# A change to a kernel

A Trainium2 kernel in Tile. Each change is traced through the code before it is run; then its result is given, and at the end why.

## The inputs

From the reference program:

~~~python
kernel_name = 'mk_adj_resnorm_d4_adj_256_2de995'
~~~

The reference program's inputs, by name, type and shape:

~~~text
x: float32 [3327, 256]
adj: int32 [3327, 3327]
L0_gnn_W_src_w: float32 [256, 256]
L0_gnn_W_src_b: float32 [256]
L0_gnn_W_tgt_w: float32 [256, 256]
L0_gnn_W_tgt_b: float32 [256]
L0_gnn_a_w: float32 [256]
L1_gnn_W: float32 [256, 256]
L1_gnn_a: float32 [512]
L2_gnn_W_fc: float32 [256, 256]
L2_gnn_b_fc: float32 [256]
L2_gnn_w_att: float32 [512]
L2_gnn_b_att: float32 []
L3_gnn_t: float32 []
L3_gnn_W1: float32 [4, 256, 64]
L3_gnn_a1: float32 [4, 128]
L3_gnn_W2: float32 [4, 256, 64]
L3_gnn_a2: float32 [4, 128]
~~~

## The kernel

This version passes the check below. Parts that the changes do not touch are left out, as marked.

~~~python
from contextlib import ExitStack
import concourse.bass as bass
import concourse.tile as tile
from concourse import mybir
from concourse.masks import make_identity
from concourse._compat import with_exitstack
F32 = mybir.dt.float32
BF16 = mybir.dt.bfloat16
I32 = mybir.dt.int32
U32 = mybir.dt.uint32
U16 = mybir.dt.uint16
AF = mybir.ActivationFunctionType
ALU = mybir.AluOpType
AX = mybir.AxisListType
PSUM = bass.MemoryType.PSUM
DRAM = bass.MemoryType.DRAM
P = 128
BANK = 512
SLOPE = 0.2
# ... lines 20 to 26 stand in the diff
LEVELS = {
    4: (56, 38, 34, 30),
    6: (56, 39, 36, 33, 31, 28),
    7: (56, 40, 37, 35, 32, 30, 28),
    9: (56, 40, 37, 35, 33, 32, 30, 29, 27),
# ... lines 32 to 38 stand in the diff
    tc: tile.TileContext,
    x: bass.AP,
    x_t: bass.AP,
    adj: bass.AP,
    adj_t: bass.AP,
    w_src_t: bass.AP,
    b_src: bass.AP,
    w_tgt_t: bass.AP,
    b_tgt: bass.AP,
# ... lines 48 to 59 left out
):
    nc = tc.nc
    n, dim = x.shape
    nt = -(-n // P)
    kc = dim // P
# ... lines 65 to 67 left out
    def rows_of(it):
        return min(P, n - it * P)
    ctx.enter_context(nc.allow_non_contiguous_dma(reason="biases as columns, weights by heads"))
    const = ctx.enter_context(tc.tile_pool(name="const", bufs=1))
    nodes = ctx.enter_context(tc.tile_pool(name="nodes", bufs=1))
    small = ctx.enter_context(tc.tile_pool(name="small", bufs=4))
    dram = ctx.enter_context(tc.tile_pool(name="dram", bufs=1, space=DRAM))
    ident = const.tile([P, P], F32, name="ident")
# ... lines 76 to 92 left out
    def copy_rows(engine, dst, src):
        rows = dst.shape[0]
        whole = rows // 16 * 16
        for lo, hi in ((0, whole), (whole, rows)):
            if lo < hi:
                engine.dma_start(dst[lo:hi], src[lo:hi])
# ... lines 99 to 102 left out
    def load_row(work, src, name, tag=None):
        size = src.shape[0]
# ... lines 105 to 118 left out
            t = work.tile([P, dim], F32, tag="spread", name="dots", bufs=4)
# ... lines 120 to 124 left out
        pn = rows_of(it)
# ... lines 126 to 165 left out
    def residual_norm(work, dst, acc, total, skip, pn):
        inv = small.tile([P, 1], F32, tag="inv", name="inv")
        nc.vector.reciprocal(inv[:pn], total[:pn])
        y = work.tile([P, dim], F32, tag="spread", name="y")
        nc.vector.scalar_tensor_tensor(
            y[:pn], acc, inv[:pn], skip, op0=ALU.mult, op1=ALU.add
        )
        norm(dst, y[:pn], pn)
    sizes = [nt // 4 + (b < nt % 4) for b in range(4)]
# ... lines 175 to 183 stand in the diff
        mv = small.tile([P, len(block), 2], F32, tag="mvs", name="mvs")
        if rows_of(block[-1]) < P:
            nc.vector.memset(mv, 1.0)
        for s, it in enumerate(block):
            pn = rows_of(it)
# ... lines 189 to 201 left out
        for s, it in enumerate(block):
# ... lines 203 to 210 left out
    def sparse0(lost):
        GROUP, TURNS, LEAD, SPREAD = 4, 22, 8, 8
        starts = [sum(SETS[:s]) for s in range(len(SETS))]
        with ExitStack() as s0:
            const0 = s0.enter_context(tc.tile_pool(name="s_const", bufs=1))
# ... lines 216 to 222 stand in the diff
                        mybir.EngineType.PE, mybir.EngineType.DVE, mybir.EngineType.Activation,
                        mybir.EngineType.Pool,
                    }
                )
            )
            w_tgt = const0.tile([P, kc, ROW], F32, name="w_tgt0")
            nc.sync.dma_start(w_tgt[:, :, :dim], w_tgt_t.rearrange("(c p) f -> p c f", p=P))
            nc.vector.memset(w_tgt[:, :, dim:], 0.0)
            a_row = load_row(const0, a_w, "a_row")
# ... lines 232 to 241 stand in the diff
                nc.vector.tensor_reduce(w_tgt[:, c, dim : dim + 1], t, axis=AX.X, op=ALU.add)
            nc.vector.tensor_scalar_mul(
                w_tgt[:, :, dim], w_tgt[:, :, dim], SLOPE
# ... lines 245 to 276 stand in the diff
                return own_d[s][at0 : at0 + P, :]
            def columns_of(it):
                pn = rows_of(it)
# ... lines 280 to 282 left out
            def project(p, xt, pn, weight, bias=None):
# ... lines 284 to 288 left out
                if bias is not None:
                    nc.tensor.matmul(
                        p[:pn, : weight.shape[2]], ones[:1, :pn], bias, start=False, stop=True
                    )
            def targets(it):
                xt, pn = columns_of(it)
                row = io0.tile([P, ROW], F32, tag="row", name="row", bufs=3)
                if pn < P:
                    nc.vector.memset(row, 0.0)
                pt = ps0.tile([P, BANK], F32, tag="acc", name="pt")
                project(pt, xt, pn, w_tgt, bt_row)
# ... lines 300 to 318 stand in the diff
                for s, size in enumerate(SETS)
            ]
# ... lines 321 to 393 stand in the diff
                            nc.vector.match_replace(
# ... lines 395 to 437 stand in the diff
                    )
                nc.vector.tensor_copy(ranks_i[:, :size], ranks[:, :size])
                placed[s] = ranks_i, payloads
                if s == 0:
                    permute(size, ranks, ranks_i, payloads)
                yield
            def permute(size, ranks, ranks_i, payloads):
                at = io0.tile([P, 2, max(SETS)], F32, tag="places", name="places", bufs=1)
                tile_i, tile_f, row_f = ranks_i[:, :size], at[:, 0, :size], at[:, 1, :size]
                nc.vector.tensor_scalar(
                    tile_i, tile_i, 7, None, op0=ALU.logical_shift_right
                )
                nc.vector.tensor_copy(tile_f, tile_i)
# ... lines 451 to 473 stand in the diff
                        pick[:, :size, None].to_broadcast([P, size, KMAX + 2]), op=ALU.mult,
                    )
                    nc.tensor.matmul(
                        sorted_ps[:, :cols], unit, moving.rearrange("p t k -> p (t k)"),
                        start=(t == 0), stop=(t == size - 1),
                    )
                lst = io0.tile([P, max(SETS), KMAX + 2], U32, tag="lst", name="lst")
# ... lines 481 to 484 left out
            def write_list(s, t):
                ranks_i, payloads = placed[s]
# ... lines 487 to 497 left out
            pens = {}
# ... lines 499 to 506 left out
            def cuts_of(kt):
                ends = list(range(0, kt, GROUP)) + [kt]
# ... lines 509 to 515 left out
            def gather_own(s, t):
                entry = held[s, t] = {"g": {}}
                lst = entry["lst"] = listed[s][:, t, :]
                own = entry["own"] = io0.tile([P, OWN], F32, tag="own", name="own_of", bufs=4)
# ... lines 520 to 523 left out
            def gather(q):
# ... lines 525 to 527 left out
                entry = held[s, t]
                g = gath.tile([P, GROUP, ROW], F32, tag=f"g{(q + SHIFT) % TURNS}", name="g")
                for k in range(k0, k1):
                    nc.gpsimd.indirect_dma_start(
                        out=g[:, k - k0, :], out_offset=None, in_=table_d[:, :],
                        in_offset=bass.IndirectOffsetOnAxis(
                            ap=entry["lst"][:, k : k + 1], axis=0
                        ),
                    )
                    if k % 2 and between:
                        between.pop(0)()
# ... lines 539 to 590 stand in the diff
                nc.vector.tensor_reduce(
                    top, sc[:, : kt + 1], axis=AX.X, op=ALU.max, negate=True
                )
                total = entry["total"] = io0.tile([P, 1], F32, tag="total", name="total", bufs=3)
                w = entry["w"] = io0.tile([P, KMAX + 1], F32, tag="w0", name="w0", bufs=3)
                nc.scalar.activation(
                    w[:, : kt + 1], sc[:, : kt + 1], AF.Exp, bias=top, accum_out=total
                )
            def combine(s, t, i):
                entry = held[s, t]
                kt, w = places[s, t], entry["w"]
                k0, k1 = cuts_of(kt)[i]
                g = entry["g"][k0]
                def scale(rows, k):
                    nc.scalar.activation(rows, rows, AF.Copy, scale=w[:, k : k + 1])
                def add_up(dst, rows, start=False, stop=False):
# ... lines 607 to 613 stand in the diff
                acc, m = entry["acc"], k1 - k0
                pairs = [g[:, k : k + 2, :dim] for k in range(0, m - 1, 2)]
                if i == 0:
                    for x, rows in enumerate(pairs):
                        add_up(acc, rows, start=x == 0)
                    add_up(acc[:, 0, :], own_row)
                else:
                    if m % 2:
                        add_up(acc[:, 1, :], g[:, m - 1, :dim])
                    for x, rows in enumerate(pairs):
                        add_up(acc, rows, stop=k1 == kt and x == len(pairs) - 1)
            def add_input(s, t):
                entry = held[s, t]
                inv = io0.tile([P, 1], F32, tag="inv0", name="inv0")
# ... lines 628 to 634 stand in the diff
                    y, entry["acc"][:, 1, :], inv, y, op0=ALU.mult, op1=ALU.add
                )
            def put_back(s, t):
                entry = held.pop((s, t))
                nc.gpsimd.indirect_dma_start(
                    out=sums_d[s][:, :],
                    out_offset=bass.IndirectOffsetOnAxis(
                        ap=entry["lst"][:, KMAX : KMAX + 1], axis=0
# ... lines 643 to 654 left out
            def settle(s):
# ... lines 656 to 667 left out
                size = SETS[s]
# ... lines 669 to 684 left out
            columns1 = const0.tile([P, EARLY], F32, name="columns1")
            rows1 = []
            turned1 = {}
            def load_next():
                nc.sync.dma_start(w1[:, :, :dim], l1_w_t.rearrange("(c p) f -> p c f", p=P))
                for v in (l1_a[dim:], l1_a[:dim]):
                    t = io0.tile([P, dim], F32, tag="minus", name="row1")
                    nc.sync.dma_start(
# ... lines 693 to 701 stand in the diff
                    nc.vector.tensor_mul(t, w1[:, c, :dim], rows1[x])
                    nc.vector.tensor_reduce(
# ... lines 704 to 710 stand in the diff
                    )
# ... lines 712 to 718 stand in the diff
                nc.scalar.activation(f[:, dim : dim + 1], last, AF.Exp)
                nc.scalar.activation(f[:, dim + 1 : dim + 2], last, AF.Exp, scale=SLOPE - 1.0)
                nc.scalar.activation(
                    columns1[:, it : it + 1], p[:, dim + 1 :], AF.Exp, scale=1.0 - SLOPE
                )
                nc.scalar.activation(f[:, :dim], p[:, :dim], AF.Copy, scale=f[:, dim : dim + 1])
                at0 = it * P
# ... lines 726 to 737 stand in the diff
            nc.vector.memset(none, 0.0)
            nc.vector.memset(none[:, dim : dim + 1], -FAR)
            nc.scalar.dma_start(table_d[0:1, :], none)
            first = neighbours(0)
# ... lines 742 to 747 stand in the diff
            ends, begins = {}, {}
            for q, (key, k0, k1) in enumerate(parts):
                if k1 == places[key]:
                    ends[q] = key
                if k0 == 0 and key[1] == 0:
                    begins[key[0]] = q
# ... lines 754 to 767 left out
            for q, key in ends.items():
                count = len(cuts_of(places[key]))
# ... lines 770 to 778 left out
            at = begins[len(SETS) - 1]
            at_step(at - 12, load_next)
            at_step(at - 6, dots_next, 0)
            at_step(at - 4, dots_next, 1)
            for s in range(len(SETS) - 1):
                for it in range(starts[s], starts[s] + SETS[s]):
                    at_step(at, turn_next, it)
                    at_step(at + 2, project_next, it)
                    at += 2
                if s == len(SETS) - 3:
# ... lines 789 to 795 stand in the diff
                at_step(at, read_lists, s)
                at -= SETS[s] // 2 + 1
# ... lines 798 to 804 stand in the diff
            done = 0
            for q in range(len(parts)):
                left = [(d, c) for d, c in owed.items() if d >= q]
                goal = max((-(-(c - done) // (d - q + 1)) for d, c in left), default=0)
                for _ in range(goal):
                    while next(ahead[0], ahead) is ahead:
                        ahead.pop(0)
# ... lines 812 to 819 left out
                if q in ends:
                    weights(*ends[q])
            for q in sorted(due):
                for what in due[q]:
                    what()
# ... lines 825 to 830 stand in the diff
                for _ in range(4):
                    yield
# ... lines 833 to 839 left out
    def dense0():
        with ExitStack() as l0:
            work = l0.enter_context(tc.tile_pool(name="work0", bufs=2))
            proj0 = l0.enter_context(tc.tile_pool(name="proj0", bufs=1))
            proj = proj0.tile([P, nt, dim], F32, name="proj")
            const0 = l0.enter_context(tc.tile_pool(name="const0", bufs=1))
            big0 = l0.enter_context(tc.tile_pool(name="big0", bufs=1))
            io0 = l0.enter_context(tc.tile_pool(name="io0", bufs=2))
            relus = l0.enter_context(tc.tile_pool(name="relus", bufs=8))
            ps_sc = l0.enter_context(tc.tile_pool(name="ps_sc", bufs=2, space=PSUM))
            ps0 = l0.enter_context(tc.tile_pool(name="ps0", bufs=1, space=PSUM))
            w_src = load_weight(work, w_src_t, 0, "w_src")
# ... lines 852 to 871 left out
                    pg = ps_sc.tile([P, BANK], F32, tag="sc", name="pg")
# ... lines 873 to 885 left out
                    pg = ps_sc.tile([P, BANK], F32, tag="sc", name="pr")
# ... lines 887 to 902 left out
            def finish0(it, z):
# ... lines 904 to 911 left out
                acc = ps0.tile([P, dim], F32, tag="acc", name="acc0")
# ... lines 913 to 916 left out
            for it in range(nt):
# ... lines 918 to 937 left out
                for lo, hi in zip(cuts, cuts[1:]):
                    width = hi - lo
                    adj_i = io0.tile([P, widest], I32, tag="adj", name="adj_i")
# ... lines 941 to 946 left out
                    sc = ps_sc.tile([P, width_sc], F32, tag="sc", name="sc")
# ... lines 948 to 959 left out
                    for q in range(G):
                        groups = [g for g in range(P // G) if g * G + q < pn]
                        for c in range(kc):
                            rs = []
                            for g in groups:
                                i = g * G + q
                                r = relus.tile([P, widest], F32, tag="relu", name="relu")
                                if turn % 8 in (1, 4, 6):
                                    nc.scalar.activation(
                                        r[:, :width], tgt_t[:, c, lo:hi], AF.Relu,
                                        bias=src[:, c, i : i + 1],
# ... lines 971 to 998 left out
    def layers(rs, early=0, rest=None):
        work = rs.enter_context(tc.tile_pool(name="work", bufs=2))
        feats = rs.enter_context(tc.tile_pool(name="feats", bufs=1))
        rates = rs.enter_context(tc.tile_pool(name="rates", bufs=1))
        edges = rs.enter_context(tc.tile_pool(name="edges", bufs=3))
        turn_p = rs.enter_context(tc.tile_pool(name="turn_p", bufs=1))
        ps = rs.enter_context(tc.tile_pool(name="ps", bufs=1, space=PSUM))
        spare = [0]
        def bank(i):
            return ps.tile([P, BANK], F32, tag=f"b{i}", name=f"acc{i}")
# ... lines 1009 to 1078 left out
                row = work.tile([P, P], F32, tag="spread", name="rate_rows", bufs=4)
# ... lines 1080 to 1101 left out
        def adjacent(j, b, first=False):
# ... lines 1103 to 1105 left out
            at = edges.tile([P, wide], BF16, tag="at", name="at")
# ... lines 1107 to 1142 left out
        def work_off(steps=1):
# ... lines 1144 to 1185 left out
                    inv = small.tile([P, 1], F32, tag="inv", name="inv")
# ... lines 1187 to 1228 left out
                o = turn_p.tile([P, pairs, wide], F32, tag="ht", name="o")
# ... lines 1230 to 1326 left out
                both = work.tile([P, 2, 2 * P], F32, tag="spread", name="both", bufs=4)
# ... lines 1328 to 1364 left out
            def load(t):
                nc.sync.dma_start(t[:, :, :dim], w.rearrange("(c p) f -> p c f", p=P))
                return load_row(work, row_src, "src", "spread"), load_row(work, row_dst, "dst", "spread")
            return load
        def load_heads(w, a):
            def load(t):
                for k in range(kc):
                    nc.sync.dma_start(
                        t[:, k, :dim].rearrange("p (h d) -> p h d", h=heads),
                        w[:, k * P : (k + 1) * P, :].rearrange("h p d -> p h d"),
                    )
                rows = []
                for s, name in enumerate(("src", "dst")):
                    r = work.tile([P, dim], F32, tag="spread", name=name, bufs=4)
                    nc.sync.dma_start(
                        r.rearrange("p (h d) -> p h d", h=heads),
                        bass.AP(
                            tensor=a.tensor, offset=a.offset + s * hd,
                            ap=[[0, P], [2 * hd, heads], [1, hd]],
                        ),
                    )
                    rows.append(r)
                return rows
# ... lines 1388 to 1402 left out
        for b, block in enumerate(blocks):
# ... lines 1404 to 1443 left out
    lost = nodes.tile([P, 2 * nt], F32, name="lost")
# ... lines 1445 to 1448 left out
    with ExitStack() as fs:
        ps_f = fs.enter_context(tc.tile_pool(name="ps_f", bufs=1, space=PSUM))
# ... lines 1451 to 1454 left out
        marks = ps_f.tile([1, 1], F32, name="marks")
        nc.tensor.matmul(marks, most[:, 0:1], most[:, 1:2], start=True, stop=True)
        marks_i = small.tile([1, 1], I32, tag="marks", name="marks_i")
# ... lines 1458 to 1509 left out
~~~

## The check

Each version is built for the chip and then run in the instruction-level simulator with its race detector on. The run must end, and the outputs must be finite and agree with the reference within bounds. A version can fail by a data race, a semaphore race, a deadlock, NaN or inf, wrong values, a read of memory that it has not written, or a refusal by the build. The simulator fills memory that was never written with NaN and refuses most reads of bytes that still belong to an earlier tile. Tile gives a tile its slot at its first write; tiles of one tag take their slots in the order in which the code first writes them, while other ready work may be reordered; a deadlock over slots is found when the kernel is built. The race detector takes semaphore waits and drains, with what follows from them, as order. Queue order serves between TensorE's matmuls and transposes, except in the row-tile case below; on another engine it does not order a compute instruction's write after an earlier compute instruction's read, whatever the distance. It also counts as data races, when nothing orders them, two engines on one PSUM bank and 32-partition quadrant, reads included; two matmuls from different row tiles of one tiling mode into one bank and quadrant; and two Pool instructions in which different Q7 cores both read or both write the same 16 partitions, the cores being counted from each operand's start partition. A wait on an engine's compute instruction covers its earlier compute instructions. Most reads of SBUF or PSUM bytes last written under another tensor's name are refused, padding included.

## Change 1, to the kernel above

~~~diff
--- before.py
+++ after.py
@@ -20,7 +20,6 @@
 EPS = 1e-5
 BIG = 1e30
 KMAX = 56
-CHUNK = 104
 FIRST = 3
 BASE = 4096
 SETS = (4, 7, 9, 6)
@@ -32,7 +31,9 @@
 }
 FAR = 1e6
 ROW = 260
-OWN = 772
+AT_X = 260
+AT_TGT = 516
+OWN = 776
 @with_exitstack
 def gat_stack(
     ctx: ExitStack,
@@ -175,9 +176,7 @@
     firsts = [sum(sizes[:b]) for b in range(4)]
     blocks = [list(range(f, f + s)) for f, s in zip(firsts, sizes)]
     wide = max(sizes) * P
-    assert nt % 2 == 0
-    halves = [(0, nt // 2 * P), (nt // 2 * P, n)]
-    wider = max(max(SETS), nt // 2) * P
+    banks_n = [(lo, min(n, lo + BANK)) for lo in range(0, n, BANK)]
     def cols_of(block):
         return block[0] * P, min(n, (block[-1] + 1) * P)
     def norms(block, ys):
@@ -216,7 +215,6 @@
             io0 = s0.enter_context(tc.tile_pool(name="s_io", bufs=2))
             gath = s0.enter_context(tc.tile_pool(name="gath", bufs=1))
             ps0 = s0.enter_context(tc.tile_pool(name="s_ps", bufs=2, space=PSUM))
-            assert max(SETS) * P <= 3 * BANK
             s0.enter_context(
                 tc.manual_schedule(
                     engines={
@@ -232,10 +230,12 @@
             bt_row = const0.tile([1, ROW], F32, name="bt_row")
             nc.vector.memset(bt_row, 0.0)
             nc.sync.dma_start(bt_row[:, :dim], b_tgt[None])
-            w_src = const0.tile([P, kc, dim], F32, name="w_src0")
-            nc.scalar.dma_start(w_src, w_src_t.rearrange("(c p) f -> p c f", p=P))
-            bs_row = const0.tile([1, dim], F32, name="bs_row")
-            nc.sync.dma_start(bs_row, b_src[None])
+            w_src = const0.tile([P, kc, dim + 1], F32, name="w_src0")
+            nc.scalar.dma_start(w_src[:, :, :dim], w_src_t.rearrange("(c p) f -> p c f", p=P))
+            nc.vector.memset(w_src[:, :, dim:], 0.0)
+            bs_row = const0.tile([1, dim + 1], F32, name="bs_row")
+            nc.vector.memset(bs_row[:, dim:], BIG)
+            nc.sync.dma_start(bs_row[:, :dim], b_src[None])
             for c in range(kc):
                 t = io0.tile([P, dim], F32, tag="minus", name="dots0")
                 nc.vector.tensor_mul(t, w_tgt[:, c, :dim], a_row)
@@ -245,32 +245,65 @@
             )
             ones = const0.tile([P, P], F32, name="ones")
             nc.vector.memset(ones, 1.0)
-            off_diag = const0.tile([P, P], F32, name="off_diag")
-            nc.vector.tensor_scalar(off_diag, ident, -1.0, 1.0, op0=ALU.mult, op1=ALU.add)
-            rev = const0.tile([P, nt * P], U16, name="rev")
-            for lo, hi in halves:
-                hi = -(-hi // P) * P
-                rev_i = io0.tile([P, nt * P // 2], I32, tag="adj_i", name="rev_i")
-                nc.gpsimd.iota(
-                    rev_i[:, : hi - lo], pattern=[[1, hi - lo]], base=BASE + lo,
-                    channel_multiplier=0,
-                )
-                nc.vector.tensor_copy(rev[:, lo:hi], rev_i[:, : hi - lo])
+            a_ps = ps0.tile([P, BANK], F32, tag="a", name="a_ps", bufs=1)
+            nc.scalar.mul(a_ps[:, :dim], a_row, 1.0 - SLOPE)
+            nc.scalar.copy(a_ps[:, dim : dim + 1], ones[:, :1])
+            raised = const0.tile([P, P], BF16, name="raised")
+            nc.vector.tensor_scalar_mul(raised, ident, float(BASE))
+            minus_one = const0.tile([P, P], BF16, name="minus_one")
+            nc.vector.tensor_scalar_mul(minus_one, ident, -1.0)
+            PIECE = 2 * BANK
+            pieces = [(lo, min(n, lo + PIECE)) for lo in range(0, n, PIECE)]
+            code = const0.tile([65, BANK], BF16, name="code")
+            nc.vector.memset(code, 0.0)
+            nc.vector.memset(code[64:65, :], 1.0)
+            for row, pattern in ((0, [[16, BANK // 16], [0, 16]]), (32, [[0, BANK // 16], [1, 16]])):
+                digit = io0.tile([P, PIECE], I32, tag="adj_i", name="digit", bufs=3)
+                nc.gpsimd.iota(digit[:33, :BANK], pattern=pattern, base=0, channel_multiplier=0)
+                nc.vector.tensor_copy(code[row : row + 1, :], digit[row : row + 1, :BANK])
+            leads = const0.tile([65, len(banks_n), P], BF16, name="leads")
+            nc.vector.memset(leads, 1.0)
+            for b, (lo, _) in enumerate(banks_n):
+                nc.vector.memset(leads[64:65, b, :], float(lo))
+            upto = const0.tile([P, P], F32, name="upto")
+            digit = io0.tile([P, PIECE], I32, tag="adj_i", name="digit", bufs=3)
+            nc.gpsimd.iota(digit[:, :P], pattern=[[1, P]], base=0, channel_multiplier=0)
+            nc.vector.tensor_copy(upto, digit[:, :P])
             own_i = const0.tile([P, nt], U32, name="own_i")
             for s, size in enumerate(SETS):
                 nc.gpsimd.iota(
                     own_i[:, starts[s] : starts[s] + size], pattern=[[P, size]], base=0,
                     channel_multiplier=1,
                 )
-            own_f = const0.tile([P, nt], F32, name="own_f")
-            nc.vector.tensor_copy(own_f, own_i)
+            marks = const0.tile([P, nt, 2], F32, name="own_marks")
+            nc.vector.tensor_copy(marks[:, :, 0], own_i)
+            minus_own = const0.tile([P, nt], F32, name="minus_own")
+            nc.vector.tensor_scalar_mul(minus_own, own_i, -1.0)
+            diag_i = const0.tile([P, nt], I32, name="diag_i")
+            nc.vector.memset(diag_i, 0)
+            for lo, hi in ((0, n // P), (n // P, nt)):
+                if lo < hi:
+                    nc.scalar.dma_start(
+                        diag_i[: min(P, n - lo * P), lo:hi],
+                        bass.AP(
+                            tensor=adj.tensor, offset=adj.offset + lo * P * (n + 1),
+                            ap=[[n + 1, min(P, n - lo * P)], [P * (n + 1), hi - lo]],
+                        ),
+                    )
+            nc.vector.tensor_copy(marks[:, :, 1], diag_i)
+            counts = const0.tile([P, nt, len(pieces) + 2], F32, name="counts")
+            nc.vector.memset(counts, 0.0)
+            nc.vector.tensor_scalar(
+                counts[:, :, len(pieces)], marks[:, :, 1], -1.0, -float(KMAX),
+                op0=ALU.mult, op1=ALU.add,
+            )
             x_t_p = x_t.rearrange("(c p) n -> p c n", p=P)
             own_d = []
             for s, size in enumerate(SETS):
                 lo, hi = starts[s] * P, min(n, (starts[s] + size) * P)
                 own_d.append(dram.tile([size * P, OWN], F32, name=f"own{s}_d"))
                 if s == 0:
-                    copy_rows(nc.gpsimd, own_d[s][: hi - lo, dim : 2 * dim], x[lo:hi, :])
+                    copy_rows(nc.gpsimd, own_d[s][: hi - lo, AT_X : AT_X + dim], x[lo:hi, :])
             def own_rows(it):
                 s = max(s for s in range(len(SETS)) if starts[s] <= it)
                 at0 = (it - starts[s]) * P
@@ -300,19 +333,20 @@
                 yield
                 nc.scalar.copy(row[:pn], pt[:pn, :ROW])
                 nc.scalar.dma_start(table_d[1 + it * P : 1 + it * P + pn, :], row[:pn])
-                nc.scalar.dma_start(own_rows(it)[:, 2 * dim :], row)
+                nc.scalar.dma_start(own_rows(it)[:, AT_TGT:], row)
                 yield
             def sources(it):
                 xt, pn = columns_of(it)
-                pss = ps0.tile([P, BANK], F32, tag="ps", name="pss", bufs=1)
+                yield
+                pss = ps0.tile([P, BANK], F32, tag="v", name="pss", bufs=3)
                 project(pss, xt, pn, w_src, bs_row)
                 yield
-                minus = io0.tile([P, dim], F32, tag="minus", name="minus")
+                minus = io0.tile([P, dim + 1], F32, tag="minus", name="minus")
                 if pn < P:
                     nc.vector.memset(minus, 0.0)
-                    nc.scalar.dma_start(own_rows(it)[pn:, dim : 2 * dim], minus[pn:])
-                nc.scalar.mul(minus[:pn], pss[:pn, :dim], -1.0)
-                nc.scalar.dma_start(own_rows(it)[:, :dim], minus)
+                    nc.scalar.dma_start(own_rows(it)[pn:, AT_X : AT_X + dim], minus[pn:, :dim])
+                nc.scalar.mul(minus[:pn], pss[:pn, : dim + 1], -1.0)
+                nc.scalar.dma_start(own_rows(it)[:, : dim + 1], minus)
                 yield
             lists_d = [
                 dram.tile([size * P, KMAX + 2], U32, name=f"lists{s}_d")
@@ -321,73 +355,85 @@
             sums_d = [
                 dram.tile([size * P, dim], F32, name=f"sums{s}_d") for s, size in enumerate(SETS)
             ]
-            len_c = nt * P // CHUNK
-            assert all((-(-hi // P) * P - lo) % CHUNK == 0 for lo, hi in halves)
+            def chunks_of(w):
+                if w == BANK:
+                    half = BANK // 2
+                    return [
+                        lambda v, lo=lo: v.rearrange("p (x i) -> p x i", x=2)[
+                            :, :, lo : min(half, lo + 52)
+                        ]
+                        for lo in range(0, half, 52)
+                    ]
+                count = -(-w // 104)
+                ends = [w * c // count for c in range(count + 1)]
+                return [lambda v, lo=lo, hi=hi: v[:, lo:hi] for lo, hi in zip(ends, ends[1:])]
+            chunks = [chunks_of(hi - lo) for lo, hi in banks_n]
+            len_c = sum(map(len, chunks))
             placed = {}
             listed = {}
+            def steps_of(s):
+                return SETS[s] * (len(banks_n) + 2) + 8
             def neighbours(s):
                 size = SETS[s]
                 keys = io0.tile([P, max(SETS)], F32, tag="keys", name="keys")
                 ranks = io0.tile([P, max(SETS)], F32, tag="ranks", name="ranks")
                 ranks_i = io0.tile([P, max(SETS)], U32, tag="ranks_i", name="ranks_i")
-                key_rows = ps0.tile([P, max(SETS) * P], F32, tag="keys", name="key_rows", bufs=1)
-                payloads = []
-                of_rows = iter(())
-                for t in range(size):
-                    it = starts[s] + t
-                    pn = rows_of(it)
-                    before, of_rows = of_rows, sources(it)
-                    cand = io0.tile([P, len_c, 8], F32, tag="cand", name="cand")
-                    sums = io0.tile([P, 4], F32, tag="sums", name="sums")
+                key_rows = io0.tile([P, max(SETS) * P], F32, tag="key_rows", name="key_rows", bufs=1)
+                payloads, loaded, cast, filled, cands, founds = [], {}, {}, {}, {}, {}
+                of_rows = {}
+                all_pieces = [(t, p) for t in range(size) for p in range(len(pieces))]
+                units = [(t, b) for t in range(size) for b in range(len(banks_n))]
+                def load(t, p):
+                    lo, hi = pieces[p]
+                    it, pn = starts[s] + t, rows_of(starts[s] + t)
+                    adj_i = loaded[t, p] = io0.tile(
+                        [P, PIECE], I32, tag="adj_i", name="adj_i", bufs=3
+                    )
+                    copy_rows(
+                        nc.sync, adj_i[:pn, : hi - lo], adj[it * P : it * P + pn, lo:hi]
+                    )
+                def convert(t, p):
+                    lo, hi = pieces[p]
+                    it, pn = starts[s] + t, rows_of(starts[s] + t)
+                    adj_b = cast[t, p] = io0.tile(
+                        [P, PIECE], BF16, tag="adj_b", name="adj_b", bufs=3
+                    )
                     if pn < P:
-                        nc.vector.memset(sums, 0.0)
-                    for b, (lo, hi) in enumerate(halves):
-                        w, padded = hi - lo, -(-(hi - lo) // P) * P
-                        adj_i = io0.tile([P, nt * P // 2], I32, tag="adj_i", name="adj_i")
-                        copy_rows(nc.sync, adj_i[:pn, :w], adj[it * P : it * P + pn, lo:hi])
-                        v = io0.tile([P, wider], U16, tag="num", name="num")
-                        if pn < P:
-                            nc.vector.memset(v, 0.0)
-                        elif w < padded:
-                            nc.vector.memset(v[:, w:padded], 0.0)
-                        nc.vector.scalar_tensor_tensor(
-                            v[:pn, :w], adj_i[:pn, :w], 0.0, rev[:pn, lo:hi],
-                            op0=ALU.not_equal, op1=ALU.mult, accum_out=sums[:pn, b : b + 1],
+                        nc.vector.memset(adj_b, 0.0)
+                    nc.scalar.activation(
+                        adj_b[:pn, : hi - lo], loaded.pop((t, p))[:pn, : hi - lo], AF.Copy,
+                        accum_out=counts[:pn, it, p : p + 1],
+                    )
+                def fill(t, b):
+                    lo, hi = banks_n[b]
+                    w, at0 = hi - lo, lo % PIECE
+                    adj_b = cast[t, lo // PIECE]
+                    v = filled[t, b] = ps0.tile([P, BANK], F32, tag="v", name="v", bufs=3)
+                    nc.tensor.matmul(v[:, :w], leads[:, b, :], code[:, :w], start=True, stop=False)
+                    own0 = (starts[s] + t) * P
+                    own = lo <= own0 < hi
+                    nc.tensor.matmul(
+                        v[:, :w], raised, adj_b[:, at0 : at0 + w], start=False, stop=not own
+                    )
+                    if own:
+                        wo = min(P, hi - own0)
+                        nc.tensor.matmul(
+                            v[:, own0 - lo : own0 - lo + wo], raised, minus_one[:, :wo],
+                            start=False, stop=True,
                         )
-                        if lo <= it * P < hi:
-                            at0 = it * P - lo
-                            own_v = v[:, at0 : at0 + P]
-                            junk = io0.tile([P, P], F32, tag="junk", name="junk")
-                            nc.vector.scalar_tensor_tensor(
-                                junk, own_v, -1.0, ident, op0=ALU.mult, op1=ALU.mult,
-                                accum_out=sums[:, 2:3],
-                            )
-                            nc.vector.tensor_mul(own_v, own_v, off_diag)
-                        chunks = padded // CHUNK
-                        spread_v = v[:, :padded].rearrange(
-                            "p (x c i) -> p c x i", x=2, i=CHUNK // 2
-                        )
-                        for c in range(chunks):
-                            if c == chunks // 2:
-                                next(of_rows if b else before, None)
-                                yield
-                            nc.vector.max(
-                                cand[:, lo // CHUNK + c, :], spread_v[:, c, :, :]
-                            )
-                        yield
-                    few = io0.tile([P, FIRST * len_c + 9], F32, tag="few", name="few")
-                    nc.vector.tensor_copy(
-                        few[:, : FIRST * len_c].rearrange("p (c f) -> p c f", f=FIRST),
-                        cand[:, :, :FIRST],
-                    )
-                    nc.vector.max(few[:, FIRST * len_c : FIRST * len_c + 8], cand[:, :, FIRST:])
-                    nc.vector.tensor_reduce(
-                        sums[:, 3:4], few[:, : FIRST * len_c + 8], axis=AX.X, op=ALU.add, negate=True
-                    )
-                    lack = few[:, FIRST * len_c + 8 :]
-                    nc.vector.tensor_reduce(lack, sums, axis=AX.X, op=ALU.add)
-                    nc.vector.tensor_scalar_min(lack, lack, float(BASE + n - 1))
-                    found = io0.tile([P, KMAX], F32, tag="found", name="found")
+                def scan(t, b):
+                    if b == 0:
+                        cands[t] = io0.tile([P, 8 + 8 * len_c], F32, tag="cand", name="cand")
+                    spread = cands[t][:, 8:].rearrange("p (f c) -> p c f", f=8)
+                    v, w = filled.pop((t, b)), banks_n[b][1] - banks_n[b][0]
+                    c0 = sum(map(len, chunks[:b]))
+                    for c, view in enumerate(chunks[b]):
+                        nc.vector.max(spread[:, c0 + c, :], view(v[:, :w]))
+                def sort(t):
+                    cand = cands.pop(t)
+                    few = cand[:, : 8 + FIRST * len_c]
+                    nc.vector.max(cand[:, :8], cand[:, 8 + FIRST * len_c :])
+                    found = founds[t] = io0.tile([P, KMAX], F32, tag="found", name="found")
                     for r in range(0, KMAX, 8):
                         nc.vector.max(found[:, r : r + 8], few)
                         if r + 8 < KMAX:
@@ -395,43 +441,83 @@
                                 out=few, in_to_replace=found[:, r : r + 8], in_values=few,
                                 imm_value=0.0,
                             )
-                    yield
-                    nc.vector.tensor_reduce(
-                        sums[:, 3:4], found, axis=AX.X, op=ALU.add, negate=True
-                    )
-                    nc.vector.tensor_reduce(lost[:, it : it + 1], sums, axis=AX.X, op=ALU.add)
+                def note(t):
+                    it, found = starts[s] + t, founds.pop(t)
                     payload = io0.tile(
                         [P, KMAX + 2], U32 if s else F32, tag=f"pay{t}", name="payload", bufs=1
                     )
                     nc.vector.tensor_scalar(
                         payload[:, :KMAX], found, 1.0 - BASE, 0.0, op0=ALU.add, op1=ALU.max
                     )
-                    nc.vector.tensor_copy(payload[:, KMAX : KMAX + 1], own_f[:, it : it + 1])
-                    nc.vector.tensor_scalar_mul(
-                        payload[:, KMAX + 1 :], sums[:, 2:3], -1.0
-                    )
+                    nc.scalar.copy(payload[:, KMAX:], marks[:, it, :])
                     payloads.append(payload)
-                    junk = io0.tile([P, P], F32, tag="junk", name="junk")
-                    count = io0.tile([P, 1], F32, tag="count", name="count")
+                    junk = io0.tile([P, KMAX], F32, tag="junk_f", name="junk")
+                    missing = counts[:, it, len(pieces) + 1 :]
                     nc.vector.tensor_scalar(
-                        junk[:, :KMAX], found, 0.0, 0.0, op0=ALU.is_gt, op1=ALU.add,
-                        accum_out=count,
-                    )
-                    nc.vector.scalar_tensor_tensor(
-                        keys[:, t : t + 1], count, 4096.0, own_f[:, it : it + 1],
-                        op0=ALU.mult, op1=ALU.subtract,
+                        junk, found, BASE - 0.5, 0.0, op0=ALU.is_lt, op1=ALU.add,
+                        accum_out=missing,
+                    )
+                def key(t):
+                    it = starts[s] + t
+                    nc.scalar.activation(
+                        keys[:, t : t + 1], counts[:, it, len(pieces) + 1 :], AF.Identity,
+                        bias=minus_own[:, it : it + 1], scale=-4096.0,
                     )
                     key_diag = io0.tile([P, P], F32, tag="key_diag", name="key_diag")
-                    nc.vector.tensor_scalar_mul(key_diag, ident, keys[:, t : t + 1])
-                    nc.tensor.matmul(
-                        key_rows[:, t * P : (t + 1) * P], ones, key_diag, start=True, stop=True
-                    )
+                    nc.scalar.activation(key_diag, ident, AF.Copy, scale=keys[:, t : t + 1])
+                    return key_diag
+                def spread_key(t, key_diag):
+                    row = ps0.tile([P, BANK], F32, tag="v", name="key_row", bufs=3)
+                    nc.tensor.matmul(row[:, :P], ones, key_diag, start=True, stop=True)
+                    return row
+                def keep_key(t, row):
+                    nc.scalar.copy(key_rows[:, t * P : (t + 1) * P], row[:, :P])
+                turning = {}
+                def turn_key(t, stage):
+                    if t < 0 or t >= size:
+                        return
+                    if stage == 0:
+                        turning[t] = key(t)
+                    elif stage == 1:
+                        turning[t] = spread_key(t, turning[t])
+                    else:
+                        keep_key(t, turning.pop(t))
+                for k in all_pieces[:3]:
+                    load(*k)
+                convert(*all_pieces[0])
+                for g in range(-2, len(units)):
+                    if g + 2 < len(units):
+                        t, b = units[g + 2]
+                        if b % 2 == 0:
+                            at = all_pieces.index((t, b // 2))
+                            if at + 1 < len(all_pieces):
+                                convert(*all_pieces[at + 1])
+                            if at + 3 < len(all_pieces):
+                                load(*all_pieces[at + 3])
+                        fill(t, b)
+                    if g >= 0:
+                        t, b = units[g]
+                        scan(t, b)
+                        if b == 0:
+                            of_rows[t] = sources(starts[s] + t)
+                            next(of_rows[t])
+                        if b in (3, 5):
+                            next(of_rows[t])
+                        if b in (1, 2, 4):
+                            turn_key(t - 1, (1, 2, 4).index(b))
+                        if b == len(banks_n) - 1:
+                            yield
+                            sort(t)
+                            yield
+                            note(t)
                     yield
-                yield
-                next(of_rows)
+                for stage in range(3):
+                    yield
+                    turn_key(size - 1, stage)
+                yield
                 yield
                 for t in range(size):
-                    junk = io0.tile([P, wider], U16, tag="num", name="junk2")
+                    junk = io0.tile([P, max(SETS) * P], U16, tag="junk_r", name="junk2", bufs=1)
                     nc.vector.tensor_scalar(
                         junk[:, : size * P], key_rows[:, : size * P], keys[:, t : t + 1], 0.0,
                         op0=ALU.is_gt, op1=ALU.add, accum_out=ranks[:, t : t + 1],
@@ -451,23 +537,20 @@
                 nc.vector.scalar_tensor_tensor(
                     row_f, tile_f, -float(P), ranks[:, :size], op0=ALU.mult, op1=ALU.add
                 )
-                nc.vector.tensor_scalar(
-                    at[:, :, :size], at[:, :, :size], float(BASE), None, op0=ALU.add
-                )
                 cols = size * (KMAX + 2)
                 assert cols <= BANK and n >= P
-                sorted_ps = ps0.tile([P, max(SETS) * P], F32, tag="keys", name="sorted", bufs=1)
+                sorted_ps = ps0.tile([P, BANK], F32, tag="v", name="sorted", bufs=3)
                 for t in range(size):
                     unit = io0.tile([P, P], F32, tag="key_diag", name="unit")
                     nc.vector.tensor_scalar(
-                        unit, rev[:, :P], row_f[:, t : t + 1], None, op0=ALU.is_equal
+                        unit, upto, row_f[:, t : t + 1], None, op0=ALU.is_equal
                     )
                     pick = io0.tile([P, max(SETS)], F32, tag="keys", name="pick")
                     nc.vector.tensor_scalar(
-                        pick[:, :size], rev[:, :size], tile_f[:, t : t + 1], None, op0=ALU.is_equal
+                        pick[:, :size], upto[:, :size], tile_f[:, t : t + 1], None, op0=ALU.is_equal
                     )
                     moving = io0.tile(
-                        [P, size, KMAX + 2], F32, tag="adj_i", name="moving"
+                        [P, size, KMAX + 2], F32, tag="moving", name="moving"
                     )
                     nc.vector.tensor_tensor(
                         moving, payloads[t][:, None, :].to_broadcast([P, size, KMAX + 2]),
@@ -539,52 +622,39 @@
                 entry["g"][k0] = g
             def lay_out(s, t):
                 entry, kt = held[s, t], places[s, t]
-                both = entry["both"] = ps0.tile([P, 2, dim], F32, tag="both", name="both")
-                nc.scalar.copy(both[:, 0, :], entry["own"][:, :dim])
-                nc.scalar.mul(both[:, 1, :], a_row, 1.0 - SLOPE)
+                minus = entry["minus"] = ps0.tile([P, BANK], F32, tag="minus", name="minus_ps")
+                nc.scalar.copy(minus[:, : dim + 1], entry["own"][:, : dim + 1])
                 if kt < KMAX:
                     at = nt + starts[s] + t
                     nc.scalar.copy(lost[:, at : at + 1], entry["lst"][:, kt : kt + 1])
             def largest(y, rows, minus_src, m):
                 nc.vector.tensor_tensor(
-                    y, rows, minus_src[:, None, :].to_broadcast([P, m, dim]), op=ALU.max
-                )
-            def weighted(y, sc, a):
+                    y, rows, minus_src[:, None, :].to_broadcast([P, m, dim + 1]), op=ALU.max
+                )
+            def weighted(y, sc):
                 nc.vector.scalar_tensor_tensor(
-                    y, y, 1.0, a, op0=ALU.mult, op1=ALU.mult, accum_out=sc
-                )
-            shares = []
-            def add_shares():
-                while shares:
-                    shares.pop(0)()
+                    y, y, 1.0, a_ps[:, : dim + 1], op0=ALU.mult, op1=ALU.mult, accum_out=sc
+                )
             def score(q):
                 (s, t), k0, k1 = parts[q]
                 entry, kt, m = held[s, t], places[s, t], k1 - k0
-                own, g = entry["own"], entry["g"][k0]
-                minus_src, a = entry["both"][:, 0, :], entry["both"][:, 1, :]
+                own, g, minus_src = entry["own"], entry["g"][k0], entry["minus"][:, : dim + 1]
                 if k0 == 0:
                     entry["sc"] = io0.tile([P, KMAX + 1], F32, tag="sc", name="sc", bufs=3)
-                    y_own = io0.tile([P, 1, dim], F32, tag="y_own", name="y_own", bufs=1)
-                    largest(y_own, own[:, None, 2 * dim : 3 * dim], minus_src, 1)
+                    y_own = io0.tile([P, 1, dim + 1], F32, tag="y_own", name="y_own", bufs=1)
+                    largest(y_own, own[:, None, AT_TGT : AT_TGT + dim + 1], minus_src, 1)
                 sc = entry["sc"]
-                y = io0.tile([P, GROUP, dim], F32, tag="y0", name="y0")
-                largest(y[:, :m, :], g[:, :m, :dim], minus_src, m)
-                add_shares()
+                y = io0.tile([P, GROUP, dim + 1], F32, tag="y0", name="y0")
+                largest(y[:, :m, :], g[:, :m, : dim + 1], minus_src, m)
                 if k0 == 0:
-                    weighted(y_own[:, 0, :], sc[:, kt : kt + 1], a)
-                    shares.append(
-                        lambda: nc.vector.scalar_tensor_tensor(
-                            sc[:, kt : kt + 1], sc[:, kt : kt + 1], pens[s][:, t : t + 1],
-                            own[:, 3 * dim : 3 * dim + 1], op0=ALU.add, op1=ALU.add,
-                        )
-                    )
+                    weighted(y_own[:, 0, :], sc[:, kt : kt + 1])
                 for i in range(m):
-                    weighted(y[:, i, :], sc[:, k0 + i : k0 + i + 1], a)
-                shares.append(
-                    lambda: nc.vector.tensor_add(sc[:, k0:k1], sc[:, k0:k1], g[:, :m, dim])
-                )
+                    weighted(y[:, i, :], sc[:, k0 + i : k0 + i + 1])
+                if k0 == 0:
+                    nc.vector.tensor_add(
+                        sc[:, kt : kt + 1], sc[:, kt : kt + 1], pens[s][:, t : t + 1]
+                    )
             def weights(s, t):
-                add_shares()
                 entry = held[s, t]
                 kt, sc = places[s, t], entry["sc"]
                 top = io0.tile([P, 1], F32, tag="top", name="top")
@@ -607,7 +677,7 @@
                     nc.tensor.matmul(dst, ident, rows, start=start, stop=stop)
                 if i == 0:
                     entry["acc"] = ps0.tile([P, 2, dim], F32, tag="acc", name="acc0")
-                    own_row = entry["own"][:, 2 * dim : 3 * dim]
+                    own_row = entry["own"][:, AT_TGT : AT_TGT + dim]
                     scale(own_row, kt)
                 for k in range(k0, k1):
                     scale(g[:, k - k0, :dim], k)
@@ -628,7 +698,7 @@
                 nc.vector.reciprocal(inv, entry["total"])
                 y = entry["y"] = io0.tile([P, dim], F32, tag="hs", name="hs")
                 nc.vector.scalar_tensor_tensor(
-                    y, entry["acc"][:, 0, :], inv, entry["own"][:, dim : 2 * dim],
+                    y, entry["acc"][:, 0, :], inv, entry["own"][:, AT_X : AT_X + dim],
                     op0=ALU.mult, op1=ALU.add,
                 )
                 nc.vector.scalar_tensor_tensor(
@@ -693,9 +763,8 @@
                         t, bass.AP(tensor=v.tensor, offset=v.offset, ap=[[0, P], [1, dim]])
                     )
                     rows1.append(t)
-                turned1["bank"] = ps0.tile(
-                    [P, max(SETS) * P], F32, tag="keys", name="early", bufs=1
-                )
+            def early_bank():
+                return ps0.tile([P, BANK], F32, tag="v", name="early", bufs=3)
             def dots_next(x):
                 for c in range(kc):
                     t = io0.tile([P, dim], F32, tag="hs", name="dots1")
@@ -704,7 +773,7 @@
                         w1[:, c, dim + x : dim + x + 1], t, axis=AX.X, op=ALU.add
                     )
             def turn_next(it):
-                bank = turned1["bank"]
+                bank = early_bank()
                 for k in range(kc):
                     nc.tensor.transpose(
                         bank[:, k * P : (k + 1) * P], h[it][:, k * P : (k + 1) * P], ident
@@ -712,7 +781,7 @@
                 ht = turned1[it] = io0.tile([P, kc, P], F32, tag="xt", name="ht1", bufs=4)
                 nc.scalar.copy(ht, bank[:, : kc * P].rearrange("p (k i) -> p k i", k=kc))
             def project_next(it):
-                ht, p = turned1.pop(it), turned1["bank"][:, BANK : BANK + dim + 2]
+                ht, p = turned1.pop(it), early_bank()[:, : dim + 2]
                 project(p, ht, P, w1)
                 f = io0.tile([P, ROW], F32, tag="row", name="feat1", bufs=3)
                 last = p[:, dim : dim + 1]
@@ -726,12 +795,12 @@
                 nc.sync.dma_start(feats_d[at0 : at0 + P, :], f[:, : dim + 2])
                 for b, block in enumerate(blocks):
                     if it == block[-1]:
-                        m, t = turned1["bank"][:, 2 * BANK : 2 * BANK + P], len(block)
+                        m, t = early_bank()[:, :P], len(block)
                         nc.tensor.matmul(
                             m[:t], columns1[:, block[0] : block[0] + t], ident, start=True,
                             stop=True,
                         )
-                        row = io0.tile([P, P], F32, tag="junk", name="rate_rows1")
+                        row = io0.tile([P, P], F32, tag="key_diag", name="rate_rows1")
                         nc.scalar.copy(row[:t], m[:t])
                         nc.sync.dma_start(rate1_d[b][:, :], row[:t])
             none = io0.tile([1, ROW], F32, tag="row", name="none", bufs=3)
@@ -742,6 +811,7 @@
             for it in range(nt):
                 for _ in targets(it):
                     pass
+                next(first, None)
                 next(first, None)
             for _ in first:
                 pass
@@ -789,7 +859,7 @@
                     at = max(at, begins[len(SETS) - 1] + 38)
             for s in range(1, len(SETS)):
                 lo, hi = starts[s] * P, min(n, (starts[s] + SETS[s]) * P)
-                copy_rows(nc.sync, own_d[s][: hi - lo, dim : 2 * dim], x[lo:hi, :])
+                copy_rows(nc.sync, own_d[s][: hi - lo, AT_X : AT_X + dim], x[lo:hi, :])
             ahead, owed, steps = [], {}, 0
             for s in range(1, len(SETS)):
                 at = begins[s] - LEAD - 2
@@ -798,7 +868,7 @@
                 for it in range(SETS[s]):
                     at_step(at, between.append, lambda s=s, it=it: write_list(s, it))
                 ahead.append(neighbours(s))
-                steps += 6 * SETS[s] + 3
+                steps += steps_of(s)
                 owed[at] = steps
             for q in range(LEAD):
                 gather(q)
@@ -825,6 +895,7 @@
                 while between:
                     between.pop(0)()
             assert not between
+            nc.vector.tensor_reduce(lost[:, :nt], counts, axis=AX.X, op=ALU.add)
             def last_group():
                 s = len(SETS) - 1
                 take(s)
~~~

### Trace

1. Hunks in order.
   - Constants: CHUNK is gone. AT_X=260, AT_TGT=516, OWN=776 (was 772). `banks_n` replaces `halves`.
   - Constants in `sparse0`: `w_src` and `bs_row` gain a column. `a_ps` is a PSUM tile. New are `raised`, `minus_one`, `code`, `leads`, `upto`, `own_marks`, `minus_own`, `diag_i`, `counts`.
   - `own_d`: x goes to AT_X and the target row to AT_TGT. `sources` gains a first yield and writes dim+1 columns.
   - `neighbours`: load, convert (ACT), fill (PE, tag "v", 3 bufs), scan and sort (DVE), with key rows moved to SBUF.
   - `permute`: uses `upto` and takes its PSUM from "v".
   - `lay_out`/`score`: 257 columns, tag "minus", `a_ps`. `combine`/`add_input`: new offsets.
   - Early layer-1 banks come from "v". `steps_of` replaces a formula. `lost` is reduced from `counts`.

2. Sizes. SETS sums to 26, so nt=26 and 3200 < n <= 3328. `banks_n` has 7 entries, the last from 3072. `pieces` has 4, the last from 3072. dim is 256, since the old OWN was 772 = 3*256+4 and ROW is 260.

3. Does PSUM fit? The tags are a (1), v (3), acc (2) and minus (2), which makes 8 banks. Before, keys took 3, ps 1, both 2 and acc 2. Equal, so it fits on the printed tags.

4. Are the bf16 codes exact? `code` row 0 holds 16*i up to 496, row 32 holds 0..15 and row 64 holds 1. `leads` row 64 holds 0, 512, ..., 3072, and 2560 = 1.25*2048 is exact. The other rows of `code` are zero and meet ones. The sum in fp32 PSUM is the column index, plus 4096 where adj is 1, minus 4096 on the own diagonal. A diagonal entry is then below 4096 either way. Starts at partitions 0, 32 and 64 are written by `memset` and `tensor_copy`, and K=65 reads exactly the 65 written rows.

5. Accumulation flags in `fill`: the first matmul has start=True over [:, :w] and the others start=False. The third covers columns own0-lo to +wo inside the same bank. One group per bank is open, so the `first_mm` clearing that the Trainium skill describes on the PSUM page meets no second group.

6. Scan shapes. A full bank gives lo=0,52,104,156,208: five views, the last 2x48. The last bank, w up to 256, gives 3 views of at least 43. len_c is 33 when w > 208. `cand` is 8+264 wide, and `spread` is f-major, so columns 8 to 8+99 are ranks 0..2. `max(cand[:, :8], cand[:, 107:])` reads only written columns and writes 0..7, which `few` then includes. Closed.

7. Counts. For a row: sum(adj) - diag - 56 + missing, where missing counts found < 4095.5. With k kept neighbours missing = 56-k, so the total is the number lost. Rows past pn: 0 - 0 - 56 + 56 = 0. Slots 0..3 are written by ACT, 4 by DVE, 5 by `note`, and the memset covers unwritten rows. The diagonal AP has element (p,t) at (tP+p)(n+1), right in the last tile too.

8. Key order: -4096*missing - own differs from the old key by a constant. Ranks are unchanged. `row_f` loses BASE and `upto` starts at 0, so both sides shift together.

9. Can tag "v" deadlock? PE order in a middle tile: fill b4, key_row (at b=2), fill b5, pss (at b=3), fill b6, next fill b0. key_row takes bank 2 after scan b2. Fill b5 waits for scan b3 or `keep_key`, whichever comes first. pss and fill b6 then wait for one more release each, by scan b3, b4 or b5, by `keep_key` or, for fill b6, by the `minus` copy. scan b3, b4 and b5 need only fills already ahead in PE order. `keep_key` needs key_row and the `minus` copy needs pss, both ahead as well. Converts on ACT need an adj_b slot three pieces old, whose fills are earlier. No cycle.

10. Yields: 7*size+2 in the loop, 2*size for sort and note, 3 for stages, then 2 and 1 at the end. That is 9*size+8, and `steps_of` gives size*9+8. The first set needs 44 and gets 52 calls before `for _ in first`.

11. Scores. `own[AT_TGT : AT_TGT+257]` includes the dot column, and `minus` column 256 is -BIG, so the max keeps the dot. `a_ps[:, dim]` is 1. Each DVE instruction has one PSUM tensor: minus in `largest`, `a_ps` in `weighted`. The empty row gives -FAR. The diagonal payload is now 1 rather than 4096 plus the row's own column index; the lines making `pens` are left out, so only the zero or nonzero distinction can be seen to survive.

12. Early banks: `turn_next` comes after all neighbours are due, since their last deadline is begins[3]-10. Each bank is released by its own ACT reads.

13. SBUF: the printed tiles grow roughly 4 KiB per partition. The total cannot be formed from the printed lines.

14. Who writes every column of `own_d`? `minus` goes to `own_rows(it)[:, : dim + 1]`, columns 0..256. x goes to 260..515. `row` goes to `[:, AT_TGT:]`, 516..775. Columns 257, 258 and 259 have no writer in any printed line. Under the old layout 0..255, 256..511 and 512..771 covered all 772.

15. Who reads them? `gather_own` makes `own = io0.tile([P, OWN], ...)` and fills it in the left-out lines 520 to 523, which the change does not touch. The old row had no gap, and the tile has the full row width. An indirect gather of whole rows fetches 776 elements, three of them never written. Later uses are [:257], [260:516] and [516:773], so the three values reach no arithmetic. The check still names a read of unwritten memory as a failure. The printed lines do not show whether the gather is narrower.

16. Weighing. Arithmetic, slots, PSUM banks and step counts close. The open place is the gap 257..259 in `own_d`, met at the first `gather_own` on every schedule if rows are fetched whole. Next comes unseen SBUF space. The forecast is a read of never-written DRAM. Should the check look only at values that are used, the version would pass.

Verdict before the run: it reads memory that it has not written, or goes out of bounds (chance of passing: 45 in 100).

### Result

The version produced NaN or inf.

~~~text
NonfiniteError: own0_d_200 has 384 nan elements, 0.3865979381443299% of the runs that the gather moves
~~~

## Trying a fix

Steps 14 and 15 found it. The message's 384 is 128 gathered rows of own0_d times columns 257 to 259, out of 128 * 776 elements. A repair must leave no column unwritten; closing the gap in the three offsets does so for all four sets.

~~~diff
--- before.py
+++ after.py
@@ -32,7 +32,7 @@
 FAR = 1e6
 ROW = 260
-AT_X = 260
-AT_TGT = 516
-OWN = 776
+AT_X = 257
+AT_TGT = 513
+OWN = 773
 @with_exitstack
 def gat_stack(
~~~

Columns 0..256 come from `minus`, 257..512 from x, and 513..772 from the 260 columns of `row`, so every gathered element has a writer. No instruction is added and a row of `own` is 12 bytes shorter. Odd offsets stay aligned to fp32 elements. The remaining risk is what the first gather hid: the left-out `pens` lines meeting a diagonal mark of 1, or a race in later scoring. A pass is likelier than not. Chance of passing: 74 in 100.

The patched version passed the check.

The run confirms the one hunk: it passed alone, so neither the diagonal mark of 1 nor a race showed. It was not run on a chip. The patch cures the fault, since every gathered column is now written, and adds no order. It gives up field starts at multiples of four elements. Writing `ROW` columns from a zero-padded `minus` tile would have kept them, at the price of an added memset (not run). The words "must leave no column unwritten" above are too strict: a gather that moved only written columns would also read nothing unwritten.

## Why change 1 failed

The check fills never-written memory with NaN, and a whole-row gather moves padding along with fields. The rule therefore comes from the check and the message. Before the change the three pieces abutted and filled `OWN = 772`. No printed arithmetic reads the padding, so a chip would likely copy stale bytes and ignore them (not run).

The trace in hindsight. The forecast called the fault a read of never-written memory, while the run reports the same bytes as NaN. Step 15 left the gather's width open, and the message settles that it takes the whole row.

Step 6 is false in "w up to 256, gives 3 views of at least 43". With n from 3201 to 3328, w runs from 129 to 256. A w of 129 to 208 gives 2 views of at least 64, and a w of 209 to 256 gives 3 views of at least 69.

Step 12 misstates the last deadline. `at = begins[s] - LEAD - 2` is followed by `at -= SETS[s] // 2 + 1` before `owed[at] = steps`, so for s = 3 it is begins[3] - 14, not begins[3] - 10. The neighbours are due earlier still, so the step's conclusion stands.

Step 13 left SBUF space open, and the failing version's reaching the simulator settles it. The same holds for step 9's deadlock over slots, and the patched version then ran to its end.

To carry over. When a change moves field offsets inside a DRAM row that is gathered whole, list the column ranges of all writers against the full row width. Padding that is gathered but was never written fails this check even where no arithmetic reads it.
